# A change to a kernel

A Trainium2 kernel in Tile for eight cores. Each change is traced through the code before it is run; then its result is given, and at the end why.

## The inputs

From the reference program:

~~~python
kernel_name = 'mk_adj_preln_d2_adj_512_122af1'
def setup_float32(seed: int = 0):
    np.random.seed(seed)
    _w = jnp.asarray
    def _rec_inputs():
        import jax
        import jax.numpy as jnp
        _gk = jax.random.key(0)
        x = -0.0002928 + 1 * jax.random.normal(jax.random.fold_in(_gk, 1), (3327, 512), jnp.float32)
        _a = jax.random.bernoulli(jax.random.fold_in(_gk, 2), 0.00480914, (3327, 3327))
        _a = jnp.logical_or(_a, jnp.swapaxes(_a, -1, -2))
        _a = jnp.logical_or(_a, jnp.eye(3327, dtype=bool))
        _af = _a.astype(jnp.float32)
        _af = _af * jax.random.uniform(jax.random.fold_in(_gk, 3), (3327, 3327), jnp.float32, 0.05, 5.41998)
        adj = _af
        return x, adj
    x, adj = _rec_inputs()
    def _L0_gnn_setup():
        import jax, jax.numpy as jnp
        import numpy as np
        N = 8192
        D = 512
        key = jax.random.key(0)
        ks = jax.random.split(key, 6)
        s = 1.0 / np.sqrt(D)
        return {'x': jax.random.normal(ks[0], (N, D), jnp.float32), 'spatial_encoding': jax.random.normal(ks[1], (N, N), jnp.float32), 'edge_encoding': jax.random.normal(ks[2], (N, N), jnp.float32), 'Wq': jax.random.normal(ks[3], (D, D), jnp.float32) * s, 'bq': jnp.zeros((D,), jnp.float32), 'Wk': jax.random.normal(ks[4], (D, D), jnp.float32) * s, 'bk': jnp.zeros((D,), jnp.float32), 'Wv': jax.random.normal(ks[5], (D, D), jnp.float32) * s, 'bv': jnp.zeros((D,), jnp.float32)}
    _L0_gnn_all = _L0_gnn_setup()
    _L0_gnn_in = {k: v for k, v in _L0_gnn_all.items() if k in ('Wq', 'bq', 'Wk', 'bk', 'Wv', 'bv', )}
    del _L0_gnn_all
    def _L1_gnn_setup():
        import jax, jax.numpy as jnp
        import numpy as np
        N = 4096
        D_IN = 512
        D_OUT = 512
        key = jax.random.key(0)
        k1, k2, k3 = jax.random.split(key, 3)
        X = jax.random.normal(k1, (N, D_IN), dtype=jnp.float32)
        A = jax.random.uniform(k2, (N, N), dtype=jnp.float32)
        W = jax.random.normal(k3, (D_OUT, D_IN), dtype=jnp.float32) * (1.0 / np.sqrt(D_IN))
        return {'X': X, 'A': A, 'W': W}
    _L1_gnn_all = _L1_gnn_setup()
    _L1_gnn_in = {k: v for k, v in _L1_gnn_all.items() if k in ('W', )}
    del _L1_gnn_all
    return {
        "x": x,
        "adj": adj,
        "L0_gnn_Wq": _L0_gnn_in["Wq"],
        "L0_gnn_bq": _L0_gnn_in["bq"],
        "L0_gnn_Wk": _L0_gnn_in["Wk"],
        "L0_gnn_bk": _L0_gnn_in["bk"],
        "L0_gnn_Wv": _L0_gnn_in["Wv"],
        "L0_gnn_bv": _L0_gnn_in["bv"],
        "L1_gnn_W": _L1_gnn_in["W"],
    }
def setup_inputs():
    return {k: jnp.asarray(v).astype(jnp.bfloat16) for k, v in setup_float32(0).items()}
~~~

## The kernel

This version passes the check below.

~~~python
import concourse.bass as bass
from concourse import mybir
from concourse.masks import make_identity
BF = mybir.dt.bfloat16
F32 = mybir.dt.float32
AF = mybir.ActivationFunctionType
ALU = mybir.AluOpType
AX = mybir.AxisListType
P = 128
N = 3327
D = 512
KD = 4
NT = 26
MI = 416
EPS = 1e-5
GROUP = [list(range(8))]
ISZ = [128, 128, 128, 32]
IOF = [0, 128, 256, 384]
GA = [(0, 256), (256, 160)]
ZI = [[0, 1], [2, 3]]
def input_shard_spec():
    return {}
def jcol(n):
    if n < 24:
        return 128 * (3 * (n % 8) + n // 8)
    return 3072 if n == 24 else 3199
def kk(n):
    return 127 if n == 24 else 128
def kernel(tc, ins, outs):
    nc = tc.nc
    x, adj = ins["x"], ins["adj"]
    out = outs[0]
    scale = 1.0 / (float(D) ** 0.5)
    with (
        tc.sbuf_pool(name="big", bufs=1) as big,
        tc.sbuf_pool(name="cst", bufs=1) as cst,
        tc.sbuf_pool(name="wrk", bufs=2) as wrk,
        tc.psum_pool(name="ps", bufs=8) as ps,
        tc.manual_schedule(),
    ):
        def psum(shape, dt=F32):
            return ps.tile(shape, dt, tag="ps", name="pst")
        wq = cst.tile([P, KD, D], BF, name="wq", tag="W0")
        nc.sync.dma_start(out=wq[:], in_=ins["L0_gnn_Wq"][:, :].rearrange("(k p) d -> p k d", p=P))
        ident = cst.tile([P, P], BF, name="ident")
        make_identity(nc, ident[:])
        pid = nc.partition_id()
        xo = cst.tile([P, 4, D], BF, name="xo")
        nc.scalar.dma_start(out=xo[:, 0, :], in_=x[bass.ds(pid * 384, 128), :])
        nc.scalar.preload_act_table_set("natural_log_exp_and_others")
        wks = cst.tile([P, KD, 64], BF, name="wks")
        nc.sync.dma_start(out=wks[:], in_=ins["L0_gnn_Wk"][:, bass.ds(pid * 64, 64)].rearrange("(k p) d -> p k d", p=P))
        bq = cst.tile([P, KD], BF, name="bq")
        nc.sync.dma_start(out=bq[:], in_=ins["L0_gnn_bq"][:].rearrange("(k p) -> p k", p=P))
        nc.sync.dma_start(out=xo[:, 1:3, :], in_=x[bass.ds(pid * 384 + 128, 256), :].rearrange("(t p) d -> p t d", p=P))
        nc.sync.dma_start(out=xo[0:16, 3, :], in_=x[bass.ds(pid * 16 + 3072, 16), :])
        nc.sync.dma_start(out=xo[16:32, 3, :], in_=x[bass.ds(pid * 16 + 3199, 16), :])
        an = big.tile([P, 4, N], BF, name="an", tag="B")
        ccs = [(0, 768), (768, 768), (1536, 768), (2304, 1023)]
        def adjload(ci):
            c0, cw = ccs[ci]
            a = nc.sync.dma_start(
                out=an[:, 0:3, c0:c0 + cw],
                in_=adj[bass.ds(pid * 384, 384), c0:c0 + cw].rearrange("(t p) d -> p t d", p=P),
            )
            return a
        def adjload_rem():
            nc.sync.dma_start(out=an[0:16, 3, :], in_=adj[bass.ds(pid * 16 + 3072, 16), :])
            nc.sync.dma_start(out=an[16:32, 3, :], in_=adj[bass.ds(pid * 16 + 3199, 16), :])
        adjload(0)
        ones = cst.tile([P, 1], BF, name="ones")
        nc.vector.memset(ones[:], 1.0)
        epst = cst.tile([P, 1], F32, name="epst")
        nc.vector.memset(epst[:], EPS)
        class LN:
            def __init__(self, src, n, dst):
                self.src, self.n, self.dst = src, n, dst
                self.st = wrk.tile([P, 6], F32, name="st", bufs=4)
                self.mv = wrk.tile([P, 2], F32, name="mv", bufs=4)
                self.rs = wrk.tile([P, 1], F32, name="rs", bufs=4)
                self.nb = wrk.tile([P, 1], F32, name="nb", bufs=4)
            def S(self):
                n = self.n
                nc.vector.bn_stats(out=self.st[:n], in_=self.src)
                nc.vector.bn_aggr(out=self.mv[:n], in_=self.st[:n])
            def R(self):
                n = self.n
                nc.scalar.activation(out=self.rs[:n], in_=self.mv[:n, 1:2], func=AF.Ln, bias=epst[:n])
                nc.scalar.activation(out=self.rs[:n], in_=self.rs[:n], func=AF.Exp, scale=-0.5)
            def N(self):
                n = self.n
                nc.vector.scalar_tensor_tensor(out=self.nb[:n], in0=self.mv[:n, 0:1], scalar=-1.0, in1=self.rs[:n], op0=ALU.mult, op1=ALU.mult)
                nc.scalar.activation(out=self.dst, in_=self.src, func=AF.Relu, scale=self.rs[:n], bias=self.nb[:n])
        ho = cst.tile([P, 4, D], BF, name="ho", tag="HO")
        hto = cst.tile([P, 3, KD, P], BF, name="hto", tag="W3")
        htor = cst.tile([P, KD, 32], BF, name="htor")
        hts = [big.tile([P, 8, D], BF, name=f"ht{s}", tag=f"A{s}") for s in range(3)]
        has = [big.tile([P, 8, D], BF, name=f"ha{s}", tag=f"H{s}") for s in range(3)]
        hr = big.tile([P, 2, D], BF, name="hr", tag="R0")
        at = big.tile([P, NT, MI], BF, name="at")
        gs = cst.tile([P, KD, D], BF, name="gs", tag="GS")
        gown = cst.tile([P, 320], BF, name="gown")
        nc.gpsimd.memset(gown[:], 0.0)
        gall = big.tile([P, 8, 320], BF, name="gall", tag="W1")
        crow = cst.tile([1, D], BF, name="crow")
        cb = cst.tile([P, KD], F32, name="cb")
        qts = [cst.tile([P, KD, w], BF, name=f"qt{g}", tag=f"Q{g}") for g, (_, w) in enumerate(GA)]
        sst = big.tile([P, NT, MI], F32, name="sst", tag="C")
        hrt = big.tile([P, 2, KD, P], BF, name="hrt", tag="R1")
        htcopy = []
        def hT_own(t):
            n = ISZ[t]
            pt = psum([P, KD, P], BF)
            for k in range(KD):
                nc.tensor.transpose(pt[:, k, :n], ho[:n, t, k * P:(k + 1) * P], ident[:n, :n])
            dst = hto[:, t] if t < 3 else htor[:]
            htcopy.append(nc.vector.tensor_copy(out=dst, in_=pt[:, :, :n]))
        def G():
            pg = psum([P, KD, 64])
            for m in range(KD):
                for k in range(KD):
                    nc.tensor.matmul(pg[:, m, :], lhsT=wq[:, k, m * P:(m + 1) * P], rhs=wks[:, k, :], start=(k == 0), stop=(k == KD - 1))
            pc = psum([1, 64])
            for k in range(KD):
                nc.tensor.matmul(pc[:], lhsT=bq[:, k:k + 1], rhs=wks[:, k, :], start=(k == 0), stop=(k == KD - 1))
            return pg, pc
        def gcopy(pg, pc):
            nc.vector.tensor_copy(out=gown[:, 0:256], in_=pg[:].rearrange("p a b -> p (a b)"))
            nc.vector.tensor_copy(out=gown[0:1, 256:320], in_=pc[:])
        def Gin():
            nc.vector.tensor_copy(out=gs[:].rearrange("p k (r f) -> p k r f", r=8), in_=gall[:, :, 0:256].rearrange("p r (k f) -> p k r f", k=KD))
            nc.vector.tensor_copy(out=crow[:].rearrange("p (r f) -> p r f", r=8), in_=gall[0:1, :, 256:320])
        def cvec():
            pc = psum([P, KD])
            for m in range(KD):
                nc.tensor.matmul(pc[:, m:m + 1], lhsT=crow[:, m * P:(m + 1) * P], rhs=ones[0:1, :], start=True, stop=True)
            nc.vector.tensor_scalar(out=cb[:], in0=pc[:], scalar1=scale, scalar2=None, op0=ALU.mult)
        def qp(g, then=lambda: None):
            for m in range(KD):
                pq = psum([P, GA[g][1]])
                for k in range(KD):
                    w = gs[:, k, m * P:(m + 1) * P]
                    if g == 0:
                        nc.tensor.matmul(pq[:].rearrange("p (t i) -> p t i", t=2), lhsT=w, rhs=hto[:, 0:2, k, :], start=(k == 0), stop=(k == KD - 1))
                    else:
                        nc.tensor.matmul(pq[:, 0:P], lhsT=w, rhs=hto[:, 2, k, :], start=(k == 0), stop=(k == KD - 1))
                if g == 1:
                    for k in range(KD):
                        nc.tensor.matmul(pq[:, P:P + 32], lhsT=gs[:, k, m * P:(m + 1) * P], rhs=htor[:, k, :], start=(k == 0), stop=(k == KD - 1))
                if m == 0:
                    then()
                nc.scalar.activation(out=qts[g][:, m, :], in_=pq[:], func=AF.Identity, scale=scale, bias=cb[:, m:m + 1])
        def adjT(n, eng):
            pa = psum([P, 2, 384], BF)
            for u in range(2):
                c0 = jcol(n + u)
                for i in range(3):
                    nc.tensor.transpose(pa[:, u, IOF[i]:IOF[i] + P], an[:, i, c0:c0 + P], ident[:])
            if eng == "a":
                nc.scalar.copy(out=at[:, n:n + 2, 0:384], in_=pa[:])
            else:
                nc.vector.tensor_copy(out=at[:, n:n + 2, 0:384], in_=pa[:])
        def adjT_rem():
            pa = psum([P, NT, 32], BF)
            for n in range(NT):
                c0 = jcol(n)
                nc.tensor.transpose(pa[:, n, :], an[:32, 3, c0:c0 + P], ident[:32, :32])
            nc.vector.tensor_copy(out=at[:, :, 384:416], in_=pa[:])
        def hT(n, k):
            if n < 24:
                return hts[n // 8][:, n % 8, k * P:(k + 1) * P]
            return hrt[:, n - 24, k, :]
        mxs = [cst.tile([P, 2, 256], BF, name="mx0"), cst.tile([P, 3, 160], BF, name="mx1")]
        def scores(g, n0, cnt):
            g0, w = GA[g]
            pS = psum([P, cnt, w])
            for u in range(cnt):
                for k in range(KD):
                    nc.tensor.matmul(pS[:, u, :], lhsT=hT(n0 + u, k), rhs=qts[g][:, k, :], start=(k == 0), stop=(k == KD - 1))
            dst = sst[:, n0:n0 + cnt, g0:g0 + w]
            nc.vector.scalar_tensor_tensor(out=dst, in0=at[:, n0:n0 + cnt, g0:g0 + w], scalar=2.0, in1=pS[:], op0=ALU.mult, op1=ALU.add)
            cp = nc.gpsimd.tensor_copy if g else nc.scalar.copy
            if n0 == 0:
                cp(out=mxs[g][:], in_=dst)
            else:
                sb = wrk.tile([P, cnt, w], BF, name="sb", tag="sb", bufs=3)
                cp(out=sb[:], in_=dst)
                flush_max(g)
                pend[g].append((cnt, sb))
        pend = [[], []]
        def flush_max(g):
            while pend[g]:
                cnt, sb = pend[g].pop()
                nc.vector.tensor_tensor(out=mxs[g][:, :cnt], in0=mxs[g][:, :cnt], in1=sb[:], op=ALU.max)
        mcs = cst.tile([P, 4], BF, name="mcs")
        mbs = [cst.tile([P, 1, w], F32, name=f"mb{g}") for g, (_, w) in enumerate(GA)]
        def max_f(g):
            flush_max(g)
            m = mxs[g]
            nc.vector.tensor_tensor(out=m[:, 0, :], in0=m[:, 0, :], in1=m[:, 1, :], op=ALU.max)
            if g == 1:
                nc.vector.tensor_tensor(out=m[:, 0, :], in0=m[:, 0, :], in1=m[:, 2, :], op=ALU.max)
        def max_t(g):
            w = GA[g][1]
            m = mxs[g]
            pm = psum([P, 2, P], BF)
            for q, i in enumerate(ZI[g]):
                z = ISZ[i]
                nc.tensor.transpose(pm[:z, q, :], m[:, 0, q * P:q * P + z], ident[:])
            if g == 0:
                nc.vector.reduce_max(out=mcs[:, 0:2], in_=pm[:], axis=AX.X)
            else:
                nc.vector.reduce_max(out=mcs[:, 2:3], in_=pm[:, 0, :], axis=AX.X)
                nc.vector.reduce_max(out=mcs[:32, 3:4], in_=pm[:32, 1, :], axis=AX.X)
        def max_b(g):
            pb = psum([P, GA[g][1]])
            for q, i in enumerate(ZI[g]):
                z = ISZ[i]
                nc.tensor.matmul(pb[:, q * P:q * P + z], lhsT=mcs[:z, i:i + 1].to_broadcast([z, P]), rhs=ident[:z, :z], start=True, stop=True)
            nc.scalar.copy(out=mbs[g][:, 0, :], in_=pb[:])
        pT = big.tile([P, NT, MI], BF, name="pT", tag="B")
        def expo(g, n0, cnt, eng=nc.vector):
            g0, w = GA[g]
            dd = wrk.tile([P, 2, 256], F32, name="dd", tag="dd", bufs=3)
            dv = dd[:].rearrange("p a b -> p (a b)")[:, :cnt * w].rearrange("p (a b) -> p a b", a=cnt)
            eng.tensor_tensor(out=dv, in0=sst[:, n0:n0 + cnt, g0:g0 + w], in1=mbs[g][:].to_broadcast([P, cnt, w]), op=ALU.subtract)
            nc.scalar.activation(out=pT[:, n0:n0 + cnt, g0:g0 + w], in_=dv, func=AF.Exp)
        GB = [(n, min(3, NT - n)) for n in range(0, NT, 3)]
        with tc.collective(replica_groups=GROUP, sems=8, shared_outs=[gall[:]] + [h[:] for h in hts] + [h[:] for h in has] + [hr[:]]) as cc:
            pw = psum([P, P])
            def warm(c):
                for _ in range(c):
                    nc.tensor.matmul(pw[:], lhsT=ident[:], rhs=ident[:], start=True, stop=True)
            warm(32)
            cc_inc = {}
            def send_hT(t):
                cc_inc["t", t] = cc.remote_dma_broadcast_einops(hts[t][:], hto[:, t].rearrange("p k i -> p (k i)"), remote_sem=cc.sems[t], repeat="R p f -> S p R f")
            L = [LN(xo[:ISZ[t], t, :], ISZ[t], ho[:ISZ[t], t, :]) for t in range(4)]
            L[0].S()
            L[0].R()
            L[0].N()
            gcopy(*G())
            gi = cc.remote_dma_broadcast_einops(gall[:], gown[:], remote_sem=cc.sems[7], repeat="R p f -> S p R f")
            L[1].S()
            L[1].R()
            warm(8)
            hT_own(0)
            send_hT(0)
            def after(ci, i):
                tc.add_manual_dep(adjload(ci).ins, i.ins.name, mybir.DependencyInfo(mybir.DependencyClass.Sync, mybir.DependencyReason.DATA), reason="behind a send")
            after(1, htcopy[0])
            after(2, htcopy[0])
            L[1].N()
            L[2].S()
            L[2].R()
            L[2].N()
            warm(16)
            hT_own(1)
            send_hT(1)
            after(3, htcopy[1])
            cc.wait_inc(cc.sems[7], gi, acquire=[gall[:]])
            Gin()
            adjload_rem()
            L[3].S()
            L[3].R()
            L[3].N()
            adjT(0, "v")
            hT_own(2)
            send_hT(2)
            adjT(8, "a")
            adjT(16, "v")
            hT_own(3)
            warm(8)
            ra = cc.remote_dma_broadcast_einops(hr[:, 0, :], ho[0:16, 3, :], remote_sem=cc.sems[6], repeat="R p f -> S (R p) f")
            rb = cc.remote_dma_broadcast_einops(hr[:, 1, :], ho[16:32, 3, :], remote_sem=cc.sems[6], repeat="R p f -> S (R p) f")
            hi = [cc.remote_dma_broadcast_einops(has[s][:], ho[:, s, :], remote_sem=cc.sems[3 + s], repeat="R p f -> S p R f") for s in range(3)]
            for s in range(3):
                cc.wait_inc(cc.sems[s], cc_inc["t", s], acquire=[hts[s][:]])
            cc.wait_inc(cc.sems[6], ra + rb, acquire=[hr[:]])
            for s in range(3):
                cc.wait_inc(cc.sems[3 + s], hi[s], acquire=[has[s][:]])
        qp(0, cvec)
        scores(0, 0, 2)
        for s in range(3):
            adjT(8 * s + 2, "va"[s % 2])
        for s in range(3):
            adjT(8 * s + 4, "va"[s % 2])
        scores(0, 2, 2)
        qp(1)
        for s in range(3):
            adjT(8 * s + 6, "va"[s % 2])
        scores(0, 4, 2)
        adjT(24, "a")
        for n in range(6, 24, 2):
            if n == 20:
                for u in range(2):
                    pt = psum([P, KD, P], BF)
                    for k in range(KD):
                        nc.tensor.transpose(pt[:, k, :], hr[:, u, k * P:(k + 1) * P], ident[:])
                    nc.vector.tensor_copy(out=hrt[:, u], in_=pt[:])
            scores(0, n, 2)
        scores(0, 24, 2)
        adjT_rem()
        wown = cst.tile([P, D], BF, name="wown", tag="U1")
        nc.sync.dma_start(out=wown[0:64, :], in_=ins["L0_gnn_Wv"][bass.ds(pid * 64, 64), :])
        nc.sync.dma_start(out=wown[64:128, :], in_=ins["L1_gnn_W"][bass.ds(pid * 64, 64), :])
        wto = cst.tile([P, D], BF, name="wto", tag="U0")
        wta = cst.tile([P, 8, D], BF, name="wta", tag="GS")
        bv = cst.tile([P, D], BF, name="bv")
        nc.sync.dma_start(out=bv[:], in_=ins["L0_gnn_bv"][:].partition_broadcast(P))
        dg = cst.tile([P, 4, P], BF, name="dg")
        nc.gpsimd.memset(dg[:], 0.0)
        for t in range(3):
            nc.sync.dma_start(out=dg[:, t, :], in_=adj[bass.ds(pid * 384 + 128 * t, 128), bass.ds(pid * 384 + 128 * t, 128)])
        nc.sync.dma_start(out=dg[0:16, 3, 0:16], in_=adj[bass.ds(pid * 16 + 3072, 16), bass.ds(pid * 16 + 3072, 16)])
        nc.sync.dma_start(out=dg[16:32, 3, 16:32], in_=adj[bass.ds(pid * 16 + 3199, 16), bass.ds(pid * 16 + 3199, 16)])
        def wtrans():
            pw = psum([P, KD, P], BF)
            for k in range(KD):
                nc.tensor.transpose(pw[:, k, :], wown[:, k * P:(k + 1) * P], ident[:])
            nc.scalar.copy(out=wto[:], in_=pw[:].rearrange("p a b -> p (a b)"))
        def wT(which, k):
            return wta[:, :, k * P + which * 64:k * P + which * 64 + 64]
        for q, (n, c) in enumerate(GB):
            if q == 7:
                wtrans()
            scores(1, n, c)
            if q == 1:
                max_f(0)
            if q == 2:
                max_t(0)
            if q == 3:
                max_b(0)
            if q >= 4:
                expo(0, 2 * (q - 4), 2)
        xb = cst.tile([P, 4, D], F32, name="xb")
        x1 = xb
        h1o = cst.tile([P, 4, D], BF, name="h1o", tag="W1")
        rz = cst.tile([P, 4], F32, name="rz")
        h1s = [big.tile([P, 8, D], BF, name=f"h1{s}", tag=f"A{s}") for s in range(3)]
        h1r = big.tile([P, 2, D], BF, name="h1r", tag="R1")
        uts = [cst.tile([P, KD, w], BF, name=f"ut{g}", tag=f"U{g}") for g, (_, w) in enumerate(GA)]
        def rowtile(main, rem, n):
            if n < 24:
                return main[n // 8][:, n % 8, :]
            return rem[:, n - 24, :]
        def prod(acc, main, rem, rhs, g, n, last):
            g0, w = GA[g]
            k_ = kk(n)
            r = rowtile(main, rem, n)
            for d in range(KD):
                nc.tensor.matmul(acc[d][:], lhsT=r[:k_, d * P:(d + 1) * P], rhs=rhs[:k_, n, g0:g0 + w], start=(n == 0), stop=last and n == NT - 1)
        def evac(acc, dst):
            for d in range(KD):
                if d % 2:
                    nc.vector.tensor_copy(out=dst[:, d, :], in_=acc[d][:])
                else:
                    nc.scalar.copy(out=dst[:, d, :], in_=acc[d][:])
        def zsum(g):
            pz = psum([P, 2])
            for q, i in enumerate(ZI[g]):
                z = ISZ[i]
                for n in range(NT):
                    k_ = kk(n)
                    nc.tensor.matmul(pz[:z, q:q + 1], lhsT=pT[:k_, n, IOF[i]:IOF[i] + z], rhs=ones[:k_], start=(n == 0), stop=(n == NT - 1))
            for q, i in enumerate(ZI[g]):
                z = ISZ[i]
                nc.vector.reciprocal(out=rz[:z, i:i + 1], in_=pz[:z, q:q + 1])
        def outproj(g, i):
            z = ISZ[i]
            o = IOF[i] - GA[g][0]
            po = psum([P, D])
            for d in range(KD):
                nc.tensor.matmul(po[:z], lhsT=uts[g][:, d, o:o + z], rhs=wT(0, d), start=(d == 0), stop=(d == KD - 1))
            nc.vector.scalar_tensor_tensor(out=x1[:z, i, :], in0=po[:z], scalar=rz[:z, i:i + 1], in1=xb[:z, i, :], op0=ALU.mult, op1=ALU.add)
            l = LN(x1[:z, i, :], z, h1o[:z, i, :])
            l.S()
            l.R()
            return l
        with tc.collective(replica_groups=GROUP, sems=5, shared_outs=[wta[:]] + [h[:] for h in h1s] + [h1r[:]]) as cc:
            def send(dst, src, t):
                return cc.remote_dma_broadcast_einops(dst, src, remote_sem=cc.sems[t], repeat="R p f -> S p R f")
            def sendr(dst, src):
                a = cc.remote_dma_broadcast_einops(dst[:, 0, :], src[0:16, 3, :], remote_sem=cc.sems[3], repeat="R p f -> S (R p) f")
                b = cc.remote_dma_broadcast_einops(dst[:, 1, :], src[16:32, 3, :], remote_sem=cc.sems[3], repeat="R p f -> S (R p) f")
                return a + b
            acc = [psum([P, 256]) for _ in range(KD)]
            wi = send(wta[:], wto[:], 4)
            cc.wait_inc(cc.sems[4], wi, acquire=[wta[:]])
            jobs = [lambda n=n: expo(0, n, 2, nc.gpsimd if n in (12, 18, 24) else nc.vector) for n in range(10, NT, 2)]
            for q, (n, c) in enumerate(GB):
                jobs.append(lambda n=n, c=c, q=q: expo(1, n, c, nc.gpsimd if q % 3 == 2 else nc.vector))
            for n in range(NT):
                if n == 2:
                    max_f(1)
                if n == 7:
                    max_t(1)
                if n == 10:
                    max_b(1)
                if jobs and (n % 2 == 0 or n > 12):
                    jobs.pop(0)()
                prod(acc, has, hr, pT, 0, n, True)
            evac(acc, uts[0])
            for j in jobs:
                j()
            for i in range(4):
                z = ISZ[i]
                nc.gpsimd.tensor_tensor(out=xb[:z, i, :], in0=xo[:z, i, :], in1=bv[:z], op=ALU.add)
            acc = [psum([P, 160]) for _ in range(KD)]
            for n in range(NT):
                if n == 6:
                    zsum(0)
                if n == 8:
                    l0 = outproj(0, 0)
                    l1 = outproj(0, 1)
                    l0.N()
                    e0 = send(h1s[0][:], h1o[:, 0, :], 0)
                    l1.N()
                    e1 = send(h1s[1][:], h1o[:, 1, :], 1)
                prod(acc, has, hr, pT, 1, n, True)
            evac(acc, uts[1])
            zsum(1)
            l2 = outproj(1, 2)
            l3 = outproj(1, 3)
            l2.N()
            e2 = send(h1s[2][:], h1o[:, 2, :], 2)
            l3.N()
            e3 = sendr(h1r, h1o)
            for s, e in enumerate((e0, e1, e2)):
                cc.wait_inc(cc.sems[s], e, acquire=[h1s[s][:]])
            cc.wait_inc(cc.sems[3], e3, acquire=[h1r[:]])
        dj = cst.tile([P, 4], F32, name="dj")
        dm = wrk.tile([P, 4, P], F32, name="dm", tag="dd", bufs=3)
        nc.vector.tensor_tensor(out=dm[:], in0=dg[:], in1=ident[:].unsqueeze(1).to_broadcast([P, 4, P]), op=ALU.mult)
        nc.vector.reduce_sum(out=dj[:], in_=dm[:], axis=AX.X)
        dsc = cst.tile([P, 4], F32, name="dsc")
        nc.scalar.activation(out=dsc[:], in_=dj[:], func=AF.Ln, bias=1.0)
        nc.scalar.activation(out=dsc[:], in_=dsc[:], func=AF.Exp, scale=-0.5)
        zts = [cst.tile([P, KD, w], BF, name=f"zt{g}", tag=f"Q{g}") for g, (_, w) in enumerate(GA)]
        tpo = cst.tile([P, 4, D], BF, name="tpo", tag="W0")
        tpa = big.tile([P, 3, 8, D], BF, name="tpa", tag="C")
        tps = [tpa[:, s] for s in range(3)]
        tpr = big.tile([P, 2, D], BF, name="tpr", tag="R0")
        def own(acc, g):
            for q, i in enumerate(ZI[g]):
                for d in range(KD):
                    z = ISZ[i]
                    o = IOF[i] - GA[g][0]
                    nc.tensor.matmul(acc[d][:, o:o + z], lhsT=h1o[:z, i, d * P:(d + 1) * P], rhs=ident[:z, :z], start=False, stop=(q == 1))
        def temp(g, i):
            z = ISZ[i]
            o = IOF[i] - GA[g][0]
            po = psum([P, D])
            for d in range(KD):
                nc.tensor.matmul(po[:z], lhsT=zts[g][:, d, o:o + z], rhs=wT(1, d), start=(d == 0), stop=(d == KD - 1))
            nc.scalar.activation(out=tpo[:z, i, :], in_=po[:z], func=AF.Copy, scale=dsc[:z, i:i + 1])
        oo = cst.tile([P, 4, D], BF, name="oo", tag="HO")
        identf = cst.tile([P, P], F32, name="identf")
        make_identity(nc, identf[:])
        def finish(i, src, c0=0, cw=D):
            z = ISZ[i]
            rl = wrk.tile([P, D], F32, name="rl", tag="dd", bufs=3)
            nc.scalar.activation(out=rl[:z, :cw], in_=src, func=AF.Relu, scale=dsc[:z, i:i + 1])
            nc.vector.tensor_tensor(out=oo[:z, i, c0:c0 + cw], in0=rl[:z, :cw], in1=x1[:z, i, c0:c0 + cw], op=ALU.add)
        def second(acc, i, n, c0=0, cw=D):
            k_ = kk(n)
            nc.tensor.matmul(acc[:], lhsT=at[:k_, n, IOF[i]:IOF[i] + P], rhs=rowtile(tps, tpr, n)[:k_, c0:c0 + cw], start=(n == 0), stop=False)
        def second_own(acc, i, c0=0, cw=D):
            nc.tensor.matmul(acc[:], lhsT=ident[:], rhs=tpo[:, i, c0:c0 + cw], start=False, stop=True)
        with tc.collective(replica_groups=GROUP, sems=4, shared_outs=[tpa[:], tpr[:]]) as cc:
            acc = [psum([P, 256]) for _ in range(KD)]
            for n in range(NT):
                prod(acc, h1s, h1r, at, 0, n, False)
            own(acc, 0)
            evac(acc, zts[0])
            acc = [psum([P, 160]) for _ in range(KD)]
            for n in range(NT):
                if n == 4:
                    temp(0, 0)
                    e0 = send(tps[0], tpo[:, 0, :], 0)
                    temp(0, 1)
                    e1 = send(tps[1], tpo[:, 1, :], 1)
                prod(acc, h1s, h1r, at, 1, n, False)
            own(acc, 1)
            evac(acc, zts[1])
            cc.wait_inc(cc.sems[0], e0, acquire=[tps[0]])
            a0 = psum([P, D])
            for n in range(8):
                second(a0, 0, n)
            temp(1, 2)
            e2 = send(tps[2], tpo[:, 2, :], 2)
            temp(1, 3)
            e3 = sendr(tpr, tpo)
            cc.wait_inc(cc.sems[1], e1, acquire=[tps[1]])
            cc.wait_inc(cc.sems[2], e2, acquire=[tps[2]])
            cc.wait_inc(cc.sems[3], e3, acquire=[tpr[:]])
        oa = [big.tile([P, 8, D], BF, name=f"oa{s}", tag=f"H{s}") for s in range(2)]
        ob = [big.tile([P, 8, 256], BF, name=f"ob{s}", tag=f"A{s}") for s in range(2)]
        orr = big.tile([P, 2, D], BF, name="orr", tag="R1")
        ov = out[0:3072, :].rearrange("(r t p) d -> t p r d", t=3, p=P)
        with tc.collective(replica_groups=GROUP, sems=5, shared_outs=[o[:] for o in oa] + [o[:] for o in ob] + [orr[:]]) as cc:
            a1 = psum([P, D])
            for n in range(8, 16):
                second(a0, 0, n)
            for n in range(16):
                second(a1, 1, n)
            for n in range(16, NT):
                second(a0, 0, n)
            second_own(a0, 0)
            finish(0, a0[:])
            f0 = send(oa[0][:], oo[:, 0, :], 0)
            for n in range(16, NT):
                second(a1, 1, n)
            second_own(a1, 1)
            finish(1, a1[:])
            f1 = send(oa[1][:], oo[:, 1, :], 1)
            pr = psum([P, KD, 32])
            for d in range(KD):
                for n in range(NT):
                    k_ = kk(n)
                    nc.tensor.matmul(pr[:, d, :], lhsT=rowtile(tps, tpr, n)[:k_, d * P:(d + 1) * P], rhs=at[:k_, n, 384:416], start=(n == 0), stop=False)
                nc.tensor.matmul(pr[:, d, :], lhsT=tpo[:32, 3, d * P:(d + 1) * P], rhs=ident[:32, :32], start=False, stop=True)
            rT = cst.tile([P, KD, 32], F32, name="rT")
            nc.vector.tensor_copy(out=rT[:], in_=pr[:])
            c0 = psum([P, 256])
            for n in range(NT):
                second(c0, 2, n, 0, 256)
                if n == 8:
                    pq = psum([P, D])
                    for d in range(KD):
                        nc.tensor.transpose(pq[:32, d * P:(d + 1) * P], rT[:, d, :], identf[:])
                    finish(3, pq[:32])
                    f3 = sendr(orr, oo)
            second_own(c0, 2, 0, 256)
            finish(2, c0[:], 0, 256)
            f2 = send(ob[0][:], oo[:, 2, 0:256], 2)
            c1 = psum([P, 256])
            for n in range(NT):
                second(c1, 2, n, 256, 256)
            second_own(c1, 2, 256, 256)
            finish(2, c1[:], 256, 256)
            f4 = send(ob[1][:], oo[:, 2, 256:512], 4)
            cc.wait_inc(cc.sems[0], f0, acquire=[oa[0][:]])
            cc.wait_inc(cc.sems[1], f1, acquire=[oa[1][:]])
            cc.wait_inc(cc.sems[3], f3, acquire=[orr[:]])
            cc.wait_inc(cc.sems[2], f2, acquire=[ob[0][:]])
            cc.wait_inc(cc.sems[4], f4, acquire=[ob[1][:]])
            nc.sync.dma_start(out=ov[0], in_=oa[0][:])
            nc.sync.dma_start(out=ov[1], in_=oa[1][:])
            nc.sync.dma_start(out=out[3072:3200, :], in_=orr[:, 0, :])
            nc.sync.dma_start(out=out[3200:3327, :], in_=orr[1:128, 1, :])
            nc.sync.dma_start(out=ov[2][:, :, 0:256], in_=ob[0][:])
            nc.sync.dma_start(out=ov[2][:, :, 256:512], in_=ob[1][:])
~~~

## The check

Each version is built for the chip and then run in the instruction-level simulator with its race detector on. The run must end, and the outputs must be finite and agree with the reference within bounds. A version can fail by a data race, a semaphore race, a deadlock, NaN or inf, wrong values, a read of memory that it has not written, or a refusal by the build. The simulator fills memory that was never written with NaN and refuses most reads of bytes that still belong to an earlier tile. Tile gives a tile its slot at its first write; tiles of one tag take their slots in the order in which the code first writes them, while other ready work may be reordered; a deadlock over slots is found when the kernel is built.

## Change 1, to the kernel above

~~~diff
--- before.py
+++ after.py
@@ -65,8 +65,9 @@
             )
             return a
         def adjload_rem():
-            nc.sync.dma_start(out=an[0:16, 3, :], in_=adj[bass.ds(pid * 16 + 3072, 16), :])
+            a = nc.sync.dma_start(out=an[0:16, 3, :], in_=adj[bass.ds(pid * 16 + 3072, 16), :])
             nc.sync.dma_start(out=an[16:32, 3, :], in_=adj[bass.ds(pid * 16 + 3199, 16), :])
+            return a
         adjload(0)
         ones = cst.tile([P, 1], BF, name="ones")
         nc.vector.memset(ones[:], 1.0)
@@ -129,6 +130,7 @@
             nc.vector.tensor_copy(out=gown[0:1, 256:320], in_=pc[:])
         def Gin():
             nc.vector.tensor_copy(out=gs[:].rearrange("p k (r f) -> p k r f", r=8), in_=gall[:, :, 0:256].rearrange("p r (k f) -> p k r f", k=KD))
+        def Cin():
             nc.vector.tensor_copy(out=crow[:].rearrange("p (r f) -> p r f", r=8), in_=gall[0:1, :, 256:320])
         def cvec():
             pc = psum([P, KD])
@@ -150,16 +152,20 @@
                 if m == 0:
                     then()
                 nc.scalar.activation(out=qts[g][:, m, :], in_=pq[:], func=AF.Identity, scale=scale, bias=cb[:, m:m + 1])
-        def adjT(n, eng):
+        def adjT(n, eng, defer=False):
             pa = psum([P, 2, 384], BF)
             for u in range(2):
                 c0 = jcol(n + u)
                 for i in range(3):
                     nc.tensor.transpose(pa[:, u, IOF[i]:IOF[i] + P], an[:, i, c0:c0 + P], ident[:])
-            if eng == "a":
-                nc.scalar.copy(out=at[:, n:n + 2, 0:384], in_=pa[:])
-            else:
-                nc.vector.tensor_copy(out=at[:, n:n + 2, 0:384], in_=pa[:])
+            def copy():
+                if eng == "a":
+                    nc.scalar.copy(out=at[:, n:n + 2, 0:384], in_=pa[:])
+                else:
+                    nc.vector.tensor_copy(out=at[:, n:n + 2, 0:384], in_=pa[:])
+            if defer:
+                return copy
+            copy()
         def adjT_rem():
             pa = psum([P, NT, 32], BF)
             for n in range(NT):
@@ -246,10 +252,10 @@
             warm(8)
             hT_own(0)
             send_hT(0)
-            def after(ci, i):
-                tc.add_manual_dep(adjload(ci).ins, i.ins.name, mybir.DependencyInfo(mybir.DependencyClass.Sync, mybir.DependencyReason.DATA), reason="behind a send")
-            after(1, htcopy[0])
-            after(2, htcopy[0])
+            def after(i, *dmas):
+                for d in dmas:
+                    tc.add_manual_dep(d.ins, i.ins.name, mybir.DependencyInfo(mybir.DependencyClass.Sync, mybir.DependencyReason.DATA), reason="behind a send")
+            after(htcopy[0], adjload(1), adjload(2), adjload(3))
             L[1].N()
             L[2].S()
             L[2].R()
@@ -257,20 +263,23 @@
             warm(16)
             hT_own(1)
             send_hT(1)
-            after(3, htcopy[1])
             cc.wait_inc(cc.sems[7], gi, acquire=[gall[:]])
             Gin()
-            adjload_rem()
+            c0 = adjT(0, "v", True)
+            adjT(8, "a")
+            c16 = adjT(16, "v", True)
+            hT_own(2)
+            send_hT(2)
+            Cin()
+            c0()
+            c16()
+            after(htcopy[2], adjload_rem())
+            qp(0, cvec)
             L[3].S()
             L[3].R()
             L[3].N()
-            adjT(0, "v")
-            hT_own(2)
-            send_hT(2)
-            adjT(8, "a")
-            adjT(16, "v")
+            scores(0, 0, 2)
             hT_own(3)
-            warm(8)
             ra = cc.remote_dma_broadcast_einops(hr[:, 0, :], ho[0:16, 3, :], remote_sem=cc.sems[6], repeat="R p f -> S (R p) f")
             rb = cc.remote_dma_broadcast_einops(hr[:, 1, :], ho[16:32, 3, :], remote_sem=cc.sems[6], repeat="R p f -> S (R p) f")
             hi = [cc.remote_dma_broadcast_einops(has[s][:], ho[:, s, :], remote_sem=cc.sems[3 + s], repeat="R p f -> S p R f") for s in range(3)]
@@ -279,8 +288,6 @@
             cc.wait_inc(cc.sems[6], ra + rb, acquire=[hr[:]])
             for s in range(3):
                 cc.wait_inc(cc.sems[3 + s], hi[s], acquire=[has[s][:]])
-        qp(0, cvec)
-        scores(0, 0, 2)
         for s in range(3):
             adjT(8 * s + 2, "va"[s % 2])
         for s in range(3):
~~~

### Trace

1. Hunks in order.
 - `adjload_rem` returns its first DMA, the one into `an[0:16, 3, :]`.
 - `Gin` is split: it keeps the copy `gall` to `gs`, and `Cin` copies `gall[0:1, :, 256:320]` to `crow`.
 - `adjT` gains `defer`, which returns the copy `pa` to `at` as a closure.
 - `after` takes one instruction and several DMAs; chunks 1, 2 and 3 of `an` are now tied to `htcopy[0]`.
 - Inside the first collective: three `adjT` calls, two deferred; `Cin`, `c0`, `c16`, `after(htcopy[2], adjload_rem())`, `qp(0, cvec)` and `scores(0, 0, 2)` come before `hT_own(3)` and the hr and has sends. `warm(8)` goes.
 - `qp(0, cvec)` and `scores(0, 0, 2)` leave their places after the collective.

2. Does the new `after` order things correctly? The call evaluates `adjload(1)`, `adjload(2)`, `adjload(3)` after `hT_own(0)` has appended `htcopy[0]`, so index 0 exists. Each DMA waits on a VectorE copy already issued, and that copy reads a PSUM tile filled from `ho[:, 0]`, none of which needs `an`. No cycle arises. `htcopy[2]` exists after `hT_own(2)`, since calls 0, 1 and 2 have run. Only the first remainder DMA carries the edge; the second runs free, and both write disjoint partitions 0:16 and 16:32 of `an[:, 3]`. Their first reader is `adjT_rem`, much later, through the ordinary tile dependency.

3. Do the three transposes read loaded columns? `adjT(0)`: `jcol(0)=0`, `jcol(1)=384`. `adjT(8)`: 128 and 512. `adjT(16)`: 256 and 640, ending at 768. All lie in chunk 0, `(0, 768)`, loaded by `adjload(0)`. This place is sound.

4. PSUM slots under the deferral. Tag "ps" has 8 slots of one bank. A `pa` is 2 x 384 x 2 B = 1536 B, one bank. Write order: `pw`, `pg`, `pc`, `pt` of hT_own(0), `pt` of hT_own(1), `pa0`, `pa8`, `pa16`, `pt` of hT_own(2). The ninth needs one earlier slot released; `pg` and `pc` were released by `gcopy`. Held undrained at once are `pa0`, `pa16`, perhaps `pa8`, and the new `pt`: four, plus `pw` at most. The copies `c0()` and `c16()` sit on VectorE behind `hT_own(2)`'s copy and `Cin`, neither of which waits on a slot that they hold. Then `qp(0)` takes four `pq` and one `pc`; its copies follow each. No slot deadlock shows.

5. Are `qp(0, cvec)`'s inputs in place? It reads `gs` (written by `Gin` after `cc.wait_inc(cc.sems[7], gi, acquire=[gall[:]])`), `hto[:, 0:2]` (hT_own 0 and 1), and `cvec` reads `crow` (written by `Cin`, issued before) and `ones`. With `m == 0`, `then()` runs `cvec` before the first activation reads `cb`. The second `pq` loop is for g == 1 only, so `htor` is not needed. Everything was produced locally or after an acquired wait. That closes.

6. `scores(0, 0, 2)`: u = 0 and 1, k = 0..3. The matmul is `lhsT=hT(n0 + u, k)`, and `hT(0, k)` returns `hts[0][:, 0, k*P:(k+1)*P]`; `hT(1, k)` gives `hts[0][:, 1, ...]`. The other operands are fine: `qts[0]` from step 5, `at[:, 0:2, 0:256]` from `c0()`, `sst` and `mxs[0]` fresh outputs with `n0 == 0`.
 Who writes `hts[0]`? It is in `shared_outs`, and `send_hT(0)` broadcasts `hto[:, 0]` with `repeat="R p f -> S p R f"`: slot R of the eight on every receiver comes from sender R. So `hts[0][:, 0]` comes from core 0 and `hts[0][:, 1]` from core 1. On core 5 both slots are written by other cores.

7. What orders those arrivals before the matmul on core 5? The one announcement is the increment of `remote_sem=cc.sems[0]`, and the one wait on it is `cc.wait_inc(cc.sems[s], cc_inc["t", s], acquire=[hts[s][:]])`. That loop stays where it was, after the `hi` line, while `scores(0, 0, 2)` is now before `hT_own(3)`. In the earlier version the scores followed the whole collective block, hence that wait.
 Could another wait serve? The only wait ahead of the read is on `sems[7]`, for `gall`. Sender 0 issues that gall broadcast before `send_hT(0)`, so `gall` having arrived says nothing of the later transfer. The Trainium skill's DMA page says the ordering a kernel author has is the completion semaphore, and that nothing orders DMAs across the 16 engines.
 Could a local dependency serve? If Tile treats the local `send_hT(0)` as a writer of `hts[0]`, that can at best order this core's own send, not those of cores 0 and 1. The 16 matmul trips of `qp(0)` only add time, not order.
 So the eight matmuls of this call read bytes that remote writes may still be filling, with no edge either way. This is a fault on every core.

8. The remaining places. `L[3]` and `hT_own(3)` write `ho[:, 3]` before `ra` and `rb`; unchanged in relation. `hi` sends `ho[:, s]` for s = 0..2, ready. The removed `warm(8)` carries no wait. `at[:, 16:18]` and `at[:, 8:10]` are read only later. Operand rules hold: `nc.scalar.copy` writes `mxs[0]` in SBUF from `sst` in SBUF, and VectorE takes only `pS` from PSUM.

9. Which symptom comes first? In time, `send_hT(0)` is issued far ahead: the wait on `gall`, three `adjT`, two `hT_own` and all of `qp(0)` lie between. So the bytes will probably have landed, which makes NaN or a never-written read less likely than the unordered pair itself. Whether the builder itself refuses a read of a shared output before its acquire is not shown in the printed lines.

10. Weighing: steps 2 to 5 close; steps 6 and 7 leave a read of `hts[0]` ahead of its only wait, present on every schedule. The forecast is a data race between the remote writes into `hts[0][:, 0:2]` and the TensorE reads in `scores(0, 0, 2)`. A read of unwritten memory is second, a build refusal third.

Verdict before the run: it fails with a data race (chance of passing: 4 in 100).

### Result

The version failed with a data race.

~~~text
concourse.bass_interp.WorkerRaceCondition: Worker process crashed during simulation: 1 (exit code 1), 2 (exit code 1), 3 (exit code 1), 4 (exit code 1), 5 (exit code 1), 6 (exit code 1), 7 (exit code 1), 8 (exit code 1)
Worker 1 raised bass_rust.RaceCondition: Multi-core race on ht0_141: prior op issued by core 0, current op issued by core 0 (detected on core 0)
READ(ht0_141) without proper synchronization with prior op WRITE(ht0_141) that updates collective_0_88 to 14, but this READ only waited on collective_0_88 >= 0.
Prior Instruction I-266 :  PL RemoteDMABroadcastHostgenTriggerAnt wait:S[DVE_88]>=10 out=[dt.bfloat16@ht0_141_set:[[4096, 128], [1, 4096]]] in=[dt.bfloat16@hto_139_set:[[1536, 128], [1, 512]]] contiguous_bytes=1024 remote_sem=101 remote_sem_name=collective_0_88 local_sem_update=SyncUpdate(sync_type='semaphore', id=123, ant_name='DMAHOSTGEN2_88', update_mode='sem-add-imm', update_value=16, update_reg=None) src_stride_d=0 src_stride_i=262144 src_stride_j=0 dst_stride_s=1024 dst_stride_i=262144 dst_stride_j=0 dim_i=128 dim_j=1 dst_shared=False cce=0 cce_dtype=0 replica_group_size=8 port_peer_only [cut]
Current Instruction I-2320 :  PE Ldweights wait:S[DMAHOSTGEN2_88]>=16 in=[dt.bfloat16@ht0_141_set:[[4096, 128], [1, 128]]] tile_size=(128, 128) tile_position=(0, 0)  layer=timed_kernel
Prior Instruction Traceback:
File "kernel.py", line 254, in kernel
send_hT(0)
File "kernel.py", line 243, in send_hT
cc_inc["t", t] = cc.remote_dma_broadcast_einops(hts[t][:], hto[:, t].rearrange("p k i -> p (k i)"), remote_sem=cc.sems[t], repeat="R p f -> S p R f")
~~~

## Why change 1 failed

Another version passed the same check. Against the failing version:

~~~diff
--- before.py
+++ after.py
@@ -278,12 +278,13 @@
             L[3].S()
             L[3].R()
             L[3].N()
+            cc.wait_inc(cc.sems[0], cc_inc["t", 0], acquire=[hts[0][:]])
             scores(0, 0, 2)
             hT_own(3)
             ra = cc.remote_dma_broadcast_einops(hr[:, 0, :], ho[0:16, 3, :], remote_sem=cc.sems[6], repeat="R p f -> S (R p) f")
             rb = cc.remote_dma_broadcast_einops(hr[:, 1, :], ho[16:32, 3, :], remote_sem=cc.sems[6], repeat="R p f -> S (R p) f")
             hi = [cc.remote_dma_broadcast_einops(has[s][:], ho[:, s, :], remote_sem=cc.sems[3 + s], repeat="R p f -> S p R f") for s in range(3)]
-            for s in range(3):
+            for s in range(1, 3):
                 cc.wait_inc(cc.sems[s], cc_inc["t", s], acquire=[hts[s][:]])
             cc.wait_inc(cc.sems[6], ra + rb, acquire=[hr[:]])
             for s in range(3):
~~~

`scores(0, 0, 2)` now runs before `hT_own(3)`, while the only `cc.wait_inc(cc.sems[s], cc_inc["t", s], acquire=[hts[s][:]])` still follows the `hi` line. That call only declares that the semaphore will gain the count: it holds no engine, and this core's later reads and writes of `hts[s]` wait for it, not the earlier ones, so the earlier matmuls get no wait.

The message names the pair: Pool's I-266 from `send_hT(0)`, and PE's Ldweights I-2320 reading 128 elements from the start of `ht0_141`, which is `hT(0, 0)`. The read has `S[DMAHOSTGEN2_88]>=16`, this core's send semaphore, but waits only for `collective_0_88 >= 0`. The reported write takes that semaphore to 14. Eight senders adding 2 each make 16.

In the passing kernel the scores stood after the whole collective, behind the wait. The repair declares `cc.wait_inc(cc.sems[0], ...)` just before the scores, and `range(1, 3)` avoids announcing it twice. That is a cure, since the reads then wait for all eight senders.

On a chip the version can be harmed too. The u = 1 matmuls read `hts[0][:, 1]`, which core 1 writes on seven of the eight cores' behalf as a remote sender, and nothing holds PE until that data lands. The DMA page gives the completion semaphore as the only ordering. Whether core 0's own slot, the reported pair, would be stale is not run.

The trace in hindsight. The forecast was right. Steps 6 and 7 decided it: `hts[0]` is read ahead of its only acquire. Recounted: 8 matmuls in the scores call, 16 in the loop of `qp(0)`, 1536 B per `pa`, nine PSUM tiles up to the third `hT_own`. Step 8 is false in one clause: `hT_own(3)` does not write `ho[:, 3]`, it reads it and fills `htor`; only `L[3].N()` writes `ho[:, 3]`, still ahead of `ra` and `rb`. Step 2's "the second runs free" is too strong: that DMA has no edge of its own, but it follows the first on the same `nc.sync` queue, where the first one's wait is held. Neither slip touches the verdict. Two doubts are settled. Step 7's "If Tile treats the local `send_hT(0)` as a writer" is borne out, as I-2320 waits on the local send's semaphore; the checker rejects even core 0's own pair, so that wait does not suffice for it. Step 9's open question on a builder refusal, which rested on unseen lines, is answered: the version was built and stopped in simulation. No second fault was named.

To carry over. When a reader of a broadcast's destination is moved earlier within a collective, check that the `cc.wait_inc` acquiring that buffer still precedes it in the code. A wait on another buffer's semaphore, or on the local send, does not cover the peers' writes.
